# A change to a kernel

A Trainium2 kernel in raw Bass for eight cores. Each change is traced through the code before it is run; then its result is given, and at the end why.

## The inputs

From the reference program:

~~~python
kernel_name = 'mk_cond_resid_d2_seqx_r8_51d876'
~~~

The reference program's inputs, by name, type and shape, before any split over the cores:

~~~text
x: float32 [8, 128, 256]
cond_2048: float32 [8, 256]
L0_cond_Wq: float32 [128, 128]
L0_cond_Wo: float32 [128, 128]
L1_cond_ada_w: float32 [256, 1536]
L1_cond_ada_b: float32 [1536]
L1_cond_qkv_w: float32 [256, 6144]
L1_cond_qkv_b: float32 [6144]
L1_cond_out_w: float32 [2048, 256]
L1_cond_out_b: float32 [256]
L1_cond_ffn_w1: float32 [256, 1024]
L1_cond_ffn_b1: float32 [1024]
L1_cond_ffn_w2: float32 [1024, 256]
L1_cond_ffn_b2: float32 [256]
~~~

## The kernel

This version passes the check below.

~~~python
from contextlib import ExitStack
import concourse.bass as bass
from concourse import mybir
F32 = mybir.dt.float32
F32R = mybir.dt.float32r
ALU = mybir.AluOpType
ACT = mybir.ActivationFunctionType
AX = mybir.AxisListType
P = 128
CORES = 8
T = 256
D = 128
NH0, DK = 8, 16
NH1, DH = 16, 128
DIM, INNER, MLP = T, NH1 * DH, 4 * T
KT = DIM // P
NEG = 1e30
LN_EPS = 1e-6
HEAD_ROWS = 32
MASK_ROW = DK
MAX_ROW = DK + 1
TILES = 2
TILE_HEADS = NH0 // TILES
HALF_SCALE1 = float(DH) ** -0.25
ROW = 32
ROWS = P // ROW
PAIRS = NH1 // 2
HPG = 4
GROUPS = NH1 // HPG
MB = MLP // P
AT = 4
V_STEPS = (0, 3, 5)
V_RAW, V_RING = 3, 2
SPLIT_MB = MB - 2
FIRST_BUSY, LN_BUSY = 6, (2, 1)
X_IN, W_REP, ROLES = 0, T, T + TILES * P
FRONT = ROLES + 4
MASK, TEMB, ADA_B, QKV_B, B1 = 0, T, T + 2, T + 14, T + 62
TABLE = T + 70
def row_roles():
    import numpy as np
    t = np.zeros((P, 4), np.float32)
    for j in range(TILE_HEADS):
        o = j * HEAD_ROWS
        t[o:o + DK, 0] = DK ** -0.5
        t[o + MASK_ROW] = NEG, -NEG, 1.0, 1.0
        t[o + MAX_ROW] = 0.0, 1.0, 0.0, 1.0
    return t
def build_program(nc, front, table, rows, wo_t, ada_w, w_qk, w_v, w_out, w_1, w_2, out):
    ctx = ExitStack()
    with ctx:
        def sb(name, shape, dt=F32):
            return ctx.enter_context(nc.sbuf_tensor(name, shape, dt))
        semaphores = {}
        def s(name):
            if name not in semaphores:
                semaphores[name] = ctx.enter_context(nc.semaphore("s_" + name))
            return semaphores[name]
        head = sb("head", [P, FRONT])
        x_in = head[:, X_IN:X_IN + T]
        w_rep = head[:, W_REP:ROLES].rearrange("p (g n) -> p g n", g=TILES)
        w_q = head[:, W_REP:ROLES].rearrange("p (h r) -> p h r", r=HEAD_ROWS)[:, :, 0:DK]
        role = head[:, ROLES:ROLES + 4]
        tab = sb("tab", [P, TABLE])
        mask_bc = tab[:, MASK:MASK + T]
        row_b = sb("row_b", [P, 2, P])
        temb = tab[:, TEMB:TEMB + KT]
        qkv_b = tab[:, QKV_B:QKV_B + 3 * NH1]
        ident = sb("ident", [P, P])
        ada = sb("ada", [P, 3, KT, 2 * DIM])
        temb_wide = sb("temb_wide", [P, KT, ROW])
        mod_rows = sb("mod_rows", [P, 2, P])
        gate_rows = sb("gate_rows", [P, 2, P])
        mod = sb("mod", [P, 8])
        mod_b = sb("mod_b", [P, 8])
        gate_bc = sb("gate_bc", [P, 2, DIM])
        epsilon = sb("epsilon", [P, 1])
        stats = sb("stats", [P, 2, 6])
        moments = sb("moments", [P, 2, 2])
        power = sb("power", [P, 1])
        variance = sb("variance", [P, 2])
        rstd = sb("rstd", [P, 2])
        w_o = sb("w_o", [P, 2, 2, P])
        ones_c = sb("ones_c", [P, 2, 32])
        ones = nc.const_aps.tensor(1.0, [P, P], F32)
        left = sb("left", [P, TILES, T])
        right = sb("right", [P, TILES, T])
        key_mask = sb("key_mask", [P, T])
        left_max = sb("left_max", [P, TILES, T])
        max_cols = sb("max_cols", [P, TILES, 2, P])
        v_cols = sb("v_cols", [P, 2, NH0, 2, 32])
        inv_sum0 = sb("inv_sum0", [P, 2, P])
        context0 = sb("context0", [P, 2, P])
        xm = sb("xm", [P, DIM])
        exp0 = sb("exp0", [P, NH0, 2, T])
        w1 = exp0[:, 0:4, :, :].rearrange("p h k t -> p (h k t)").rearrange("p (k n) -> p k n", k=KT)
        w2 = exp0[:, 4:8, :, :].rearrange("p h k t -> p (h k t)").rearrange("p (m n) -> p m n", m=MB)
        wqk = sb("wqk", [P, PAIRS, KT, 4, DH])
        wv = sb("wv", [P, V_RAW, KT, HPG * DH])
        wv_h = sb("wv_h", [P, V_RING, KT, HPG * DH], F32R)
        wv_l = sb("wv_l", [P, V_RING, KT, HPG * DH], F32R)
        wo = sb("wo", [P, GROUPS, HPG, DIM])
        x1_h = sb("x1_h", [P, KT, D], F32R)
        x1_l = sb("x1_l", [P, KT, D], F32R)
        w2_h = sb("w2_h", [P, MB, DIM], F32R)
        w2_l = sb("w2_l", [P, MB, DIM], F32R)
        qk = sb("qk", [P, 2, 4, D])
        v_sb = sb("v_sb", [P, 2, HPG * DH])
        nmax1 = sb("nmax1", [P, 2, 2])
        qk_b = sb("qk_b", [P, 2 * NH1])
        sum1 = sb("sum1", [P, 2, 2])
        inv1 = sb("inv1", [P, 2, 2])
        x2 = sb("x2", [P, DIM])
        warm = sb("warm", [P, 4])
        xn = sb("xn", [P, DIM])
        x1 = sb("x1", [P, KT, D])
        x2_t = sb("x2_t", [P, KT, D])
        result = sb("result", [P, DIM])
        prob = sb("prob", [P, 2, 2, D])
        prob_t = sb("prob_t", [P, 2, 2 * D])
        at = sb("at", [P, AT, 2, D])
        x_gate = sb("x_gate", [P, DIM])
        x_base = sb("x_base", [P, DIM])
        hidden = sb("hidden", [P, MB, D])
        hidden_h = sb("hidden_h", [P, MB, D], F32R)
        hidden_l = sb("hidden_l", [P, MB, D], F32R)
        psum = ctx.enter_context(nc.psum_tensor("psum", [P, 8, 512], F32))
        banks = [psum[:, i, :] for i in range(8)]
        bank_z, bank_values, bank_warm = banks[4:6], banks[6], banks[7]
        bank_out0, bank_sums, bank_context = banks[0], (banks[1], banks[3]), (banks[2], banks[4])
        bank_rows, bank_mod, bank_gates = (banks[6], banks[3], banks[6]), (banks[6], banks[5]), [banks[i] for i in (3, 5, 7, 2)]
        bank_x1 = (banks[4], banks[1])
        bank_qk = (banks[6], banks[1])
        bank_v = banks[2]
        bank_s = banks[3:5]
        bank_t, bank_o = (banks[5], banks[6]), banks[7]
        bank_a = [banks[0]] * (PAIRS - 2) + [banks[1], banks[2]]
        bank_x2 = banks[3:5]
        bank_h = [banks[i] for i in (6, 1, 2, 5)]
        bank_f = banks[0]
        def three(pe, dst, ah, al, bh, bl, start, stop):
            pe.matmul(dst, al, bh, start=start, stop=False)
            pe.matmul(dst, ah, bl, start=False, stop=False)
            return pe.matmul(dst, ah, bh, start=False, stop=stop)
        def ln_moments(dve, l, src, ready, count):
            dve.wait_ge(ready, count)
            dve.bn_stats(stats[:, l, :], src).then_inc(s(f"ln_sums{l}"), 1)
            dve.wait_ge(s(f"ln_sums{l}"), 1)
            dve.bn_aggr(moments[:, l, :], stats[:, l, :]).then_inc(s(f"ln_moments{l}"), 1)
        def ln_rstd(pool, l):
            pool.wait_ge(s(f"ln_moments{l}"), 1)
            if l == 0:
                pool.wait_ge(s("powers"), 2)
            pool.tensor_tensor(variance[:, l:l + 1], moments[:, l, 1:2], epsilon[:, :], ALU.add).then_inc(s(f"ln_variance{l}"), 1)
            pool.wait_ge(s(f"ln_variance{l}"), 1)
            pool.tensor_tensor(rstd[:, l:l + 1], variance[:, l:l + 1], power[:, :], ALU.pow).then_inc(s(f"ln_rstd{l}"), 1)
        def ln_normal(dve, l, src):
            dve.wait_ge(s(f"ln_rstd{l}"), 1)
            for k in range(KT):
                half = slice(k * P, (k + 1) * P)
                dve.tensor_scalar(xn[:, half], src[:, half], moments[:, l, 0:1], rstd[:, l:l + 1],
                                  ALU.subtract, ALU.mult).then_inc(s(f"ln_normal{l}"), 1)
        def ln_turn(pe, l, bank):
            for k in range(KT):
                pe.wait_ge(s(f"ln_normal{l}"), k + 1)
                pe.transpose(bank[k][:, 0:P], xn[:, k * P:(k + 1) * P], ident[:, :]).then_inc(s(f"ln_turned{l}"), 1)
        def ln_modulate_act(act, l, k, bank, dst):
            act.wait_ge(s("modulation"), l + 1)
            act.wait_ge(s(f"ln_turned{l}"), k + 1)
            act.activation(dst[:, k, :], bank[k][:, 0:P], ACT.Identity, bias=mod[:, 4 * l + k:4 * l + k + 1],
                           scale=mod[:, 4 * l + 2 + k:4 * l + 3 + k]).then_inc(s(f"ln_modulated{l}_{k}"), 1)
        def ln_modulate_dve(dve, l, k, bank, dst):
            dve.wait_ge(s("modulation"), l + 1)
            dve.wait_ge(s(f"ln_turned{l}"), k + 1)
            dve.tensor_scalar(dst[:, k, :], bank[k][:, 0:P], mod[:, 4 * l + 2 + k:4 * l + 3 + k], mod[:, 4 * l + k:4 * l + k + 1],
                              ALU.mult, ALU.add).then_inc(s(f"ln_modulated{l}_{k}"), 1)
        blk = ctx.enter_context(nc.Block())
        @blk.sync
        def _(sp):
            def load_ada(part):
                sp.dma_start(ada[:, part, :, :].rearrange("p k n -> p (k n)"), ada_w[part]).then_inc(s(f"ld_ada{part}"), 16)
            def load_qk(p):
                sp.dma_start(wqk[:, p, :, :, :].rearrange("p k w n -> p (k w n)"), w_qk[p])\
                  .then_inc(s(f"ld_qk{p}"), 16)
            def load_chunk(what, g):
                if what == "v" and g >= V_RAW:
                    sp.wait_ge(s("wv_split"), 2 * (g - V_RAW + 1))
                dst = (wv[:, g % V_RAW, :, :] if what == "v" else wo[:, g, :, :]).rearrange("p a n -> p (a n)")
                sp.dma_start(dst, (w_v if what == "v" else w_out)[g]).then_inc(s(f"ld_{what}{g}"), 16)
            sp.dma_start(head[:, :], front).then_inc(s("ld_front"), 16)
            sp.dma_start(tab[:, :], table).then_inc(s("ld_table"), 16)
            sp.wait_ge(s("ld_front"), 16)
            load_ada(0)
            sp.dma_start(w_o[:, :, :, :], wo_t).then_inc(s("ld_w_o"), 16)
            load_qk(0)
            load_ada(1)
            load_qk(1)
            load_chunk("v", 0)
            sp.dma_start(row_b[:, :, :].rearrange("p a n -> p (a n)"), rows).then_inc(s("ld_rows"), 16)
            load_chunk("o", 0)
            load_qk(2)
            load_chunk("v", 1)
            load_qk(3)
            load_chunk("o", 1)
            load_qk(4)
            load_chunk("v", 2)
            load_ada(2)
            sp.wait_ge(s("weighed"), 2)
            sp.wait_ge(s("qk_biased"), 2)
            sp.dma_start(w2.rearrange("p m n -> p (m n)"), w_2).then_inc(s("ld_w2"), 16)
            sp.wait_ge(s("qk_biased"), 3)
            load_qk(5)
            load_chunk("o", 2)
            sp.wait_ge(s("qk_biased"), 4)
            load_qk(6)
            load_chunk("v", 3)
            sp.wait_ge(s("qk_biased"), 5)
            load_qk(7)
            load_chunk("o", 3)
            sp.wait_ge(s("qk_biased"), 6)
            sp.dma_start(w1.rearrange("p k n -> p (k n)"), w_1).then_inc(s("ld_w1"), 16)
            sp.wait_ge(s("result"), 1)
            sp.dma_start(out, result[:, :]).then_inc(s("stored"), 16)
            sp.wait_ge(s("stored"), 16)
        @blk.gpsimd
        def _(pool):
            pool.memset(ident[:, :], 0.0).then_inc(s("zeroed"), 1)
            pool.memset(ones_c[:, :, :], 0.0).then_inc(s("zeroed"), 1)
            pool.wait_ge(s("zeroed"), 2)
            pool.affine_select(out=ident[:, :], in_=ident[:, :], compare_op=ALU.not_equal, fill=1.0, base=0,
                               pattern=[[-1, P]], channel_multiplier=1).then_inc(s("constants"), 1)
            for a in range(2):
                pool.memset(ones_c[:, a, 16 * a:16 * a + 16], 1.0).then_inc(s("constants"), 1)
            pool.memset(max_cols[:, :, :, :], 0.0).then_inc(s("max_columns_zeroed"), 1)
            pool.memset(v_cols[:, :, :, :, :], 0.0).then_inc(s("value_columns_zeroed"), 1)
            pool.memset(epsilon[:, :], LN_EPS).then_inc(s("powers"), 1)
            pool.memset(power[:, :], -0.5).then_inc(s("powers"), 1)
            pool.wait_ge(s("ld_table"), 16)
            for l in range(2):
                last = pool.tensor_scalar(mod_b[:, 4 * l:4 * l + 4], tab[:, ADA_B + 6 * l:ADA_B + 6 * l + 4], 1.0, 0.0,
                                          ALU.mult, ALU.add)
            last.then_inc(s("mod_b_copied"), 1)
            pool.wait_ge(s("mod_b_copied"), 1)
            scales = mod_b[:, :].rearrange("p (l i) -> p l i", l=2)[:, :, 2:4]
            pool.tensor_scalar(scales, scales, 1.0, None, ALU.add).then_inc(s("mod_b"), 1)
            pool.tensor_scalar(temb_wide[:, :, :], temb[:, :].unsqueeze(2).to_broadcast([P, KT, ROW]), 1.0, None, ALU.mult)\
                .then_inc(s("temb_wide"), 1)
            pool.tensor_scalar(qk_b[:, :].rearrange("p (h w) -> p w h", w=2),
                               qkv_b[:, 0:2 * NH1].rearrange("p (w h) -> p w h", w=2), HALF_SCALE1, None, ALU.mult)                .then_inc(s("qk_bias"), 1)
            pool.wait_ge(s("rows_read"), 2)
            pool.tensor_tensor(gate_rows[:, 1, :], gate_rows[:, 0, :], row_b[:, 1, :], ALU.mult).then_inc(s("gate_bias_rows"), 1)
            def wv_low(g):
                for k in range(KT):
                    pool.wait_ge(s("wv_high"), 2 * g + k + 1)
                    pool.tensor_tensor(wv_l[:, g % V_RING, k, :], wv[:, g % V_RAW, k, :], wv_h[:, g % V_RING, k, :].bitcast(F32), ALU.subtract)\
                        .then_inc(s("wv_split"), 1)
            def gate_wo(g):
                pool.wait_ge(s(f"ld_o{g}"), 16)
                for i in range(2):
                    two = slice(2 * i, 2 * i + 2)
                    pool.tensor_tensor(wo[:, g, two, :], wo[:, g, two, :],
                                       gate_bc[:, 0, :].unsqueeze(1).to_broadcast([P, 2, DIM]), ALU.mult)\
                        .then_inc(s("weights_gated"), 1)
            def gate_w2(i):
                two = slice(2 * i, 2 * i + 2)
                pool.tensor_tensor(w2[:, two, :], w2[:, two, :], gate_bc[:, 1, :].unsqueeze(1).to_broadcast([P, 2, DIM]),
                                   ALU.mult).then_inc(s("w2_gated"), 1)
            ln_rstd(pool, 0)
            wv_low(0)
            pool.wait_ge(s("gates"), ROWS)
            gate_wo(0)
            wv_low(1)
            gate_wo(1)
            wv_low(2)
            pool.wait_ge(s("ld_w2"), 16)
            for i in range(MB // 2):
                gate_w2(i)
            gate_wo(2)
            wv_low(3)
            gate_wo(3)
            for i in range(SPLIT_MB // 2):
                two = slice(2 * i, 2 * i + 2)
                pool.wait_ge(s("w2_high"), i + 1)
                pool.tensor_tensor(w2_l[:, two, :], w2[:, two, :], w2_h[:, two, :].bitcast(F32), ALU.subtract)\
                    .then_inc(s("w2_split"), 1)
            ln_rstd(pool, 1)
            pool.wait_ge(s("ln_modulated1_0"), 1)
            pool.tensor_tensor(x_base[:, :], x_base[:, :], x2[:, :], ALU.add).then_inc(s("x_base"), 1)
        @blk.tensor
        def _(pe):
            def keep_busy(n, bank):
                for _ in range(n):
                    pe.matmul(bank[:, 0:P], ones, ones, start=True, stop=True)
            def keep_busy_in_strips(n, bank):
                for _ in range(n):
                    for j in range(ROWS):
                        pe.matmul(bank[ROW * j:ROW * (j + 1), 0:P], ones[:, 0:ROW], ones, start=True, stop=True)
            def queries(g):
                if g == 0:
                    pe.wait_ge(s("ld_front"), 16)
                pe.matmul(bank_z[g][:, 0:T], w_rep[:, g, :], x_in[:, :], start=True, stop=True).then_inc(s("queries"), 1)
            def values():
                for k in range(2):
                    mm = pe.matmul(bank_values[:, k * P:(k + 1) * P], x_in[:, k * P:(k + 1) * P], w_q,
                                   start=True, stop=True)
                mm.then_inc(s("values"), 1)
            def scores_qk(g):
                pe.wait_ge(s("left"), g + 1)
                pe.wait_ge(s("right"), g + 1)
                for k in range(2):
                    for j in range(TILE_HEADS):
                        o = HEAD_ROWS * j
                        if g == 1 and k == 0 and j == 2:
                            pe.wait_ge(s("value_columns"), 1)
                        mm = pe.matmul(banks[TILE_HEADS * g + j][:, k * T:(k + 1) * T],
                                       left[o:o + MAX_ROW, g, k * P:(k + 1) * P], right[o:o + MAX_ROW, g, :],
                                       start=True, stop=True)
                        if k == 1:
                            mm.then_inc(s("scores_q"), 1)
            def max_rows(g):
                pe.wait_ge(s("row_max"), TILE_HEADS * (g + 1))
                if g == 0:
                    pe.wait_ge(s("constants"), 3)
                for k in range(2):
                    mm = pe.transpose(banks[TILE_HEADS * g][:, k * P:(k + 1) * P], max_cols[:, g, k, :], ident[:, :])
                mm.then_inc(s("max_rows"), 1)
            def scores_kq(g):
                pe.wait_ge(s("left_with_max"), g + 1)
                for k in range(2):
                    for j in range(TILE_HEADS):
                        o = HEAD_ROWS * j
                        mm = pe.matmul(banks[TILE_HEADS * g + j][:, k * T:(k + 1) * T],
                                       right[o:o + MAX_ROW + 1, g, k * P:(k + 1) * P],
                                       left_max[o:o + MAX_ROW + 1, g, :], start=True, stop=True)
                        if k == 1:
                            mm.then_inc(s("scores_k"), 1)
            def rows_of(part, last=True):
                if part == 0:
                    pe.wait_ge(s("temb_wide"), 1)
                pe.wait_ge(s(f"ld_ada{part}"), 16)
                for k in range(KT):
                    for j in range(ROWS):
                        mm = pe.matmul(bank_rows[part][ROW * j:ROW * (j + 1), 0:P], temb_wide[:, k, :],
                                       ada[:, part, k, j * P:(j + 1) * P], start=(k == 0), stop=(last and k == KT - 1))
                if last:
                    mm.then_inc(s("rows"), 1)
            def gate_rows_of():
                rows_of(1, last=False)
                pe.wait_ge(s("ld_rows"), 16)
                for j in range(ROWS):
                    mm = pe.matmul(bank_rows[1][ROW * j:ROW * (j + 1), 0:P], ones[ROW * j:ROW * j + 1, 0:ROW],
                                   row_b[ROW * j:ROW * j + 1, 0, :], start=False, stop=True)
                mm.then_inc(s("rows"), 1)
            def turn_modulation(l):
                pe.wait_ge(s("rows_read"), 1 if l == 0 else 3)
                pe.transpose(bank_mod[l][:, 0:P], mod_rows[:, l, :], ident[:, :]).then_inc(s("modulation_turned"), 1)
            def spread():
                pe.wait_ge(s("rows_read"), 2)
                pe.wait_ge(s("gate_bias_rows"), 1)
                for a in range(2):
                    for j in range(ROWS):
                        mm = pe.matmul(bank_gates[j][:, a * P:(a + 1) * P], ones[ROW * j:ROW * j + 1, :],
                                       gate_rows[ROW * j:ROW * j + 1, a, :], start=True, stop=True)
                mm.then_inc(s("spread"), 1)
            def weigh(bank, a, k, columns):
                for half in range(2):
                    for j in range(4):
                        h = 4 * a + j
                        mm = pe.matmul(bank[32 * j:32 * j + 32, 0:P], columns(k, h, half),
                                       exp0[:, h, k, half * P:(half + 1) * P],
                                       start=(k == 0 and half == 0), stop=(k == 1 and half == 1))
                return mm
            def sums(a):
                for k in range(2):
                    pe.wait_ge(s("exps"), TILE_HEADS if a == 0 else TILE_HEADS + k + 1)
                    mm = weigh(bank_sums[a], a, k, lambda k, h, half: ones_c[:, half, :])
                mm.then_inc(s("summed"), 1)
            def context(a):
                for k in range(2):
                    mm = weigh(bank_context[a], a, k, lambda k, h, half: v_cols[:, k, h, half, :])
                mm.then_inc(s("weighed"), 1)
            def add_input():
                pe.wait_ge(s("exps"), 1)
                pe.matmul(bank_out0[:, 0:T], ident[:, :], x_in[:, :], start=True, stop=False)
            def project(a):
                pe.wait_ge(s("normalised"), a + 1)
                if a == 0:
                    pe.wait_ge(s("ld_w_o"), 16)
                for half in range(2):
                    mm = pe.matmul(bank_out0[:, half * P:(half + 1) * P], w_o[:, a, half, :], context0[:, a, :],
                                   start=False, stop=(a == 1 and half == 1))
                mm.then_inc(s("projected"), 1)
            def busy_after(h, bank, strips=0):
                pe.wait_ge(s("row_max"), h)
                keep_busy(2 - strips, bank)
                keep_busy_in_strips(strips, bank)
            keep_busy(FIRST_BUSY, bank_warm)
            for g in range(TILES):
                queries(g)
            values()
            scores_qk(0)
            scores_qk(1)
            for h in range(TILE_HEADS - 1):
                busy_after(h + 1, banks[h], (2, 2, 1)[h])
            max_rows(0)
            keep_busy(2, banks[1])
            scores_kq(0)
            busy_after(TILE_HEADS + 2, banks[TILE_HEADS + 1])
            max_rows(1)
            add_input()
            scores_kq(1)
            sums(0)
            context(0)
            sums(1)
            context(1)
            project(0)
            project(1)
            rows_of(0)
            gate_rows_of()
            turn_modulation(0)
            keep_busy(1, bank_warm)
            ln_turn(pe, 0, bank_x1)
            spread()
            def project_qk(p):
                pe.wait_ge(s(f"ld_qk{p}"), 16)
                if p >= 2:
                    pe.wait_ge(s("qk_biased"), p - 1)
                for w in range(4):
                    for k in range(KT):
                        mm = pe.matmul(bank_qk[p % 2][:, w * D:(w + 1) * D], wqk[:, p, k, w, :], x1[:, k, :],
                                       start=(k == 0), stop=(k == KT - 1))
                mm.then_inc(s("qk_products"), 1)
            def project_first_qk():
                pe.wait_ge(s("ld_qk0"), 16)
                for k in range(KT):
                    pe.wait_ge(s(f"ln_modulated0_{k}"), 1)
                    for w in range(4):
                        mm = pe.matmul(bank_qk[0][:, w * D:(w + 1) * D], wqk[:, 0, k, w, :], x1[:, k, :],
                                       start=(k == 0 and w == 0), stop=(k == KT - 1 and w == 3))
                mm.then_inc(s("qk_products"), 1)
            def project_v(g):
                if g:
                    pe.wait_ge(s("v_read"), g)
                pe.wait_ge(s("wv_split"), 2 * (g + 1))
                if g == 0:
                    pe.wait_ge(s("x1_split"), 1)
                    pe.wait_ge(s("residuals"), ROWS)
                for k in range(KT):
                    mm = three(pe, bank_v[:, :], x1_h[:, k, :], x1_l[:, k, :], wv_h[:, g % V_RING, k, :],
                               wv_l[:, g % V_RING, k, :], k == 0, k == KT - 1)
                mm.then_inc(s("v_products"), 1)
            def scores(p):
                if p >= 2:
                    pe.wait_ge(s("exps1"), p - 1)
                pe.wait_ge(s("qk_biased"), p + 1)
                if p == 0:
                    pe.wait_ge(s("residuals"), ROWS)
                for a in range(2):
                    mm = pe.matmul(bank_s[p % 2][:, a * D:(a + 1) * D], qk[:, p % 2, 2 * a, :], qk[:, p % 2, 2 * a + 1, :],
                                   start=True, stop=True)
                mm.then_inc(s("scores"), 1)
            def turn(p):
                pe.wait_ge(s("probs"), p + 1)
                if 1 <= p < PAIRS - 1:
                    pe.wait_ge(s("probs_t"), p)
                for a in range(2):
                    mm = pe.transpose(bank_t[p // (PAIRS - 1)][:, a * D:(a + 1) * D], prob[:, p % 2, a, :], ident[:, :])
                mm.then_inc(s("probs_turned"), 1)
            def attend(p):
                pe.wait_ge(s("probs_t"), p + 1)
                pe.wait_ge(s("v_read"), p // 2 + 1)
                if p == 0:
                    pe.wait_ge(s("layer0_kept"), 1)
                if 0 < p < PAIRS - 2:
                    pe.wait_ge(s("attention"), p)
                for a in range(2):
                    j = 2 * (p % 2) + a
                    mm = pe.matmul(bank_a[p][:, a * D:(a + 1) * D], v_sb[:, (p // 2) % 2, j * DH:(j + 1) * DH],
                                   prob_t[:, p % 2, a * D:(a + 1) * D], start=True, stop=True)
                mm.then_inc(s("attended"), 1)
            def out_project(p):
                pe.wait_ge(s("attention"), p + 1)
                pe.wait_ge(s("weights_gated"), p + 1)
                for a in range(2):
                    mm = pe.matmul(bank_o[:, 0:DIM], at[:, p % AT, a, :], wo[:, p // 2, 2 * (p % 2) + a, :],
                                   start=(p == 0 and a == 0), stop=(p == PAIRS - 1 and a == 1))
                mm.then_inc(s("out_products"), 1)
            project_first_qk()
            project_qk(1)
            scores(0)
            project_v(0)
            scores(1)
            for p in range(PAIRS - 2):
                project_qk(p + 2)
                turn(p)
                if p in V_STEPS:
                    project_v(1 + V_STEPS.index(p))
                else:
                    out_project(p - 1 - sum(v < p for v in V_STEPS[1:]))
                attend(p)
                scores(p + 2)
            turn(PAIRS - 2)
            out_project(PAIRS - 5)
            attend(PAIRS - 2)
            out_project(PAIRS - 4)
            turn(PAIRS - 1)
            out_project(PAIRS - 3)
            attend(PAIRS - 1)
            out_project(PAIRS - 2)
            out_project(PAIRS - 1)
            rows_of(2)
            turn_modulation(1)
            keep_busy(LN_BUSY[0], bank_h[1])
            ln_turn(pe, 1, bank_x2)
            keep_busy(LN_BUSY[1], bank_h[1])
            def first_ffn_in():
                pe.wait_ge(s("ld_w1"), 16)
                for k in range(KT):
                    pe.wait_ge(s(f"ln_modulated1_{k}"), 1)
                    for m in range(2):
                        mm = pe.matmul(bank_h[m][:, 0:D], w1[:, k, m * P:(m + 1) * P], x2_t[:, k, :],
                                       start=(k == 0), stop=(k == KT - 1))
                        if k == KT - 1:
                            mm.then_inc(s("hidden_products"), 1)
            def ffn_in(m):
                if m >= len(bank_h):
                    pe.wait_ge(s("hidden"), m - len(bank_h) + 1)
                for k in range(KT):
                    mm = pe.matmul(bank_h[m % len(bank_h)][:, 0:D], w1[:, k, m * P:(m + 1) * P], x2_t[:, k, :],
                                   start=(k == 0), stop=(k == KT - 1))
                mm.then_inc(s("hidden_products"), 1)
            def ffn_out(m):
                start, stop = m == 0, m == MB - 1
                if m < SPLIT_MB:
                    pe.wait_ge(s("w2_split"), m // 2 + 1)
                    pe.wait_ge(s("hidden_low"), m + 1)
                    three(pe, bank_f[:, 0:DIM], hidden_h[:, m, :], hidden_l[:, m, :], w2_h[:, m, :], w2_l[:, m, :],
                          start, stop)
                else:
                    pe.wait_ge(s("w2_gated"), m // 2 + 1)
                    pe.wait_ge(s("hidden"), m + 1)
                    mm = pe.matmul(bank_f[:, 0:DIM], hidden[:, m, :], w2[:, m, :], start=start, stop=stop)
                if m == MB - 1:
                    mm.then_inc(s("ffn_products"), 1)
            first_ffn_in()
            ffn_in(2)
            for m in range(MB):
                if m + 3 < MB:
                    ffn_in(m + 3)
                ffn_out(m)
        @blk.scalar
        def _(act):
            act.activation(warm[:, 0:1], ones[:, 0:1], ACT.Exp)
            act.wait_ge(s("ld_front"), 16)
            act.wait_ge(s("ld_table"), 16)
            act.activation(key_mask[:, :], mask_bc[:, :], ACT.Identity, bias=role[:, 1:2], scale=role[:, 0:1])\
               .then_inc(s("key_mask"), 1)
            def exponentials(h):
                act.wait_ge(s("scores_k"), h + 1)
                act.activation(exp0[:, h, :, :].rearrange("p k t -> p (k t)"), banks[h][:, :], ACT.Exp)\
                   .then_inc(s("exps"), 1)
            def value_columns():
                act.wait_ge(s("values"), 1)
                act.wait_ge(s("value_columns_zeroed"), 1)
                v = bank_values[:, 0:2 * P].rearrange("p (k h e) -> p k h e", k=2, h=NH0)
                for half in range(2):
                    for k in range(2):
                        last = act.activation(v_cols[:, k, :, half, 16 * half:16 * half + 16], v[:, k, :, :], ACT.Copy)
                last.then_inc(s("value_columns"), 1)
            value_columns()
            for h in range(TILE_HEADS):
                exponentials(h)
            for k in range(2):
                act.wait_ge(s("scores_k"), NH0)
                act.activation(exp0[:, TILE_HEADS:NH0, k, :], psum[:, TILE_HEADS:NH0, k * T:(k + 1) * T], ACT.Exp)\
                   .then_inc(s("exps"), 1)
            def read_rows(part, dst):
                act.wait_ge(s("rows"), part + 1)
                act.activation(dst, bank_rows[part][:, 0:P], ACT.Copy).then_inc(s("rows_read"), 1)
            for k in range(KT):
                act.wait_ge(s("ld_v0"), 16)
                act.activation(wv_h[:, 0, k, :], wv[:, 0, k, :], ACT.Copy).then_inc(s("wv_high"), 1)
            read_rows(0, mod_rows[:, 0, :])
            read_rows(1, gate_rows[:, 0, :])
            ln_modulate_act(act, 0, 0, bank_x1, x1)
            act.wait_ge(s("ln_normal0"), KT)
            act.activation(xm[:, :], bank_out0[:, 0:T], ACT.Copy).then_inc(s("layer0_kept"), 1)
            act.wait_ge(s("spread"), 1)
            for j in range(ROWS):
                act.activation(gate_bc[:, j // 2, j % 2 * P:(j % 2 + 1) * P], bank_gates[j][:, 0:P], ACT.Copy)\
                   .then_inc(s("gates"), 1)
            def softmax_exp(p):
                act.wait_ge(s("row_max1"), p + 1)
                if p >= 2:
                    act.wait_ge(s("probs_turned"), p - 1)
                    act.wait_ge(s("inverse_sums1"), p - 1)
                for a in range(2):
                    last = act.activation(prob[:, p % 2, a, :], bank_s[p % 2][:, a * D:(a + 1) * D], ACT.Exp,
                                          bias=nmax1[:, p % 2, a:a + 1], scale=1.0, accum_out=sum1[:, p % 2, a:a + 1])
                last.then_inc(s("exps1"), 1)
            def softmax_scale(p):
                act.wait_ge(s("inverse_sums1"), p + 1)
                for a in range(2):
                    last = act.activation(prob[:, p % 2, a, :], prob[:, p % 2, a, :], ACT.Copy, scale=inv1[:, p % 2, a:a + 1])
                last.then_inc(s("probs"), 1)
            def wv_high(g, k):
                act.wait_ge(s(f"ld_v{g}"), 16)
                if g >= V_RING:
                    act.wait_ge(s("v_products"), g - V_RING + 1)
                act.activation(wv_h[:, g % V_RING, k, :], wv[:, g % V_RAW, k, :], ACT.Copy).then_inc(s("wv_high"), 1)
            def w2_high(i):
                act.wait_ge(s("w2_gated"), i + 1)
                act.activation(w2_h[:, 2 * i:2 * i + 2, :], w2[:, 2 * i:2 * i + 2, :], ACT.Copy).then_inc(s("w2_high"), 1)
            def values_out(g):
                act.wait_ge(s("v_products"), g + 1)
                if g >= 2:
                    act.wait_ge(s("attended"), 2 * (g - 1))
                act.activation(v_sb[:, g % 2, :], bank_v[:, :], ACT.Copy).then_inc(s("v_read"), 1)
            def probs_out(p):
                act.wait_ge(s("probs_turned"), p + 1)
                if p >= 2:
                    act.wait_ge(s("attended"), p - 1)
                act.activation(prob_t[:, p % 2, :], bank_t[p // (PAIRS - 1)][:, 0:2 * D], ACT.Copy).then_inc(s("probs_t"), 1)
            wv_high(1, 0)
            wv_high(1, 1)
            softmax_exp(0)
            softmax_scale(0)
            values_out(0)
            softmax_exp(1)
            softmax_scale(1)
            for p in range(PAIRS - 2):
                probs_out(p)
                if p in V_STEPS:
                    values_out(1 + V_STEPS.index(p))
                if p in (0, 4):
                    for k in range(KT):
                        wv_high(2 + p // 4, k)
                if p == 2:
                    w2_high(0)
                    w2_high(1)
                if p == 3:
                    w2_high(2)
                if p == PAIRS - 3:
                    probs_out(PAIRS - 2)
                softmax_exp(p + 2)
                softmax_scale(p + 2)
            probs_out(PAIRS - 1)
            act.activation(warm[:, 1:2], nmax1[:, 0, 0:1], ACT.Gelu)
            read_rows(2, mod_rows[:, 1, :])
            ln_modulate_act(act, 1, 1, bank_x2, x2_t)
            for m in range(MB):
                act.wait_ge(s("hidden_products"), m + 1)
                act.activation(hidden[:, m, :], bank_h[m % len(bank_h)][:, 0:D], ACT.Gelu,
                               bias=tab[:, B1 + m:B1 + m + 1], scale=1.0).then_inc(s("hidden"), 1)
        @blk.vector
        def _(dve):
            def left_operand(g):
                dve.wait_ge(s("queries"), g + 1)
                dve.scalar_tensor_tensor(left[:, g, :], bank_z[g][:, 0:T], role[:, 2:3], mask_bc[:, :], ALU.add, ALU.mult)\
                   .then_inc(s("left"), 1)
            def right_operand(g):
                if g == 0:
                    dve.wait_ge(s("key_mask"), 1)
                dve.scalar_tensor_tensor(right[:, g, :], bank_z[g][:, 0:T], role[:, 3:4], key_mask[:, :], ALU.add, ALU.mult)\
                   .then_inc(s("right"), 1)
            def row_max(h):
                g, j = divmod(h, TILE_HEADS)
                if h == 0:
                    dve.wait_ge(s("max_columns_zeroed"), 1)
                dve.wait_ge(s("scores_q"), h + 1)
                dve.tensor_reduce(max_cols[:, g, :, HEAD_ROWS * j + MAX_ROW],
                                  banks[h][:, :].rearrange("p (k t) -> p k t", k=2), AX.X, ALU.max, negate=True)\
                   .then_inc(s("row_max"), 1)
            def left_with_max(g):
                dve.wait_ge(s("max_rows"), g + 1)
                dve.tensor_tensor(left_max[:, g, :], banks[TILE_HEADS * g][:, 0:T], left[:, g, :], ALU.add)\
                   .then_inc(s("left_with_max"), 1)
            def divide(a):
                dve.wait_ge(s("summed"), a + 1)
                dve.reciprocal(inv_sum0[:, a, :], bank_sums[a][:, 0:P]).then_inc(s("inverse_sums"), 1)
                dve.wait_ge(s("inverse_sums"), a + 1)
                dve.wait_ge(s("weighed"), a + 1)
                dve.tensor_tensor(context0[:, a, :], bank_context[a][:, 0:P], inv_sum0[:, a, :], ALU.mult)\
                   .then_inc(s("normalised"), 1)
            def modulation(l):
                dve.wait_ge(s("modulation_turned"), l + 1)
                if l == 0:
                    dve.wait_ge(s("mod_b"), 1)
                dve.tensor_tensor(mod[:, 4 * l:4 * l + 4], bank_mod[l][:, 0:P].rearrange("p (j r) -> p j r", j=ROWS)[:, :, 0],
                                  mod_b[:, 4 * l:4 * l + 4], ALU.add).then_inc(s("modulation"), 1)
            dve.wait_ge(s("ld_table"), 16)
            for g in range(TILES):
                left_operand(g)
                right_operand(g)
            for h in range(TILE_HEADS + 1):
                row_max(h)
            left_with_max(0)
            for h in range(TILE_HEADS + 1, NH0):
                row_max(h)
            left_with_max(1)
            divide(0)
            divide(1)
            ln_moments(dve, 0, bank_out0[:, 0:T], s("projected"), 2)
            ln_normal(dve, 0, bank_out0)
            modulation(0)
            ln_modulate_dve(dve, 0, 1, bank_x1, x1)
            def qk_biased(p):
                dve.wait_ge(s("qk_products"), p + 1)
                if p >= 2:
                    dve.wait_ge(s("scores"), p - 1)
                if p == 0:
                    dve.wait_ge(s("qk_bias"), 1)
                dve.scalar_tensor_tensor(qk[:, p % 2, :, :], bank_qk[p % 2][:, :].rearrange("p (w n) -> p w n", w=4), HALF_SCALE1,
                                         qk_b[:, 4 * p:4 * p + 4].unsqueeze(2).to_broadcast([P, 4, D]), ALU.mult, ALU.add)                   .then_inc(s("qk_biased"), 1)
            def softmax_max(p):
                dve.wait_ge(s("scores"), p + 1)
                if p >= 2:
                    dve.wait_ge(s("exps1"), p - 1)
                dve.tensor_reduce(nmax1[:, p % 2, :], bank_s[p % 2][:, 0:2 * D].rearrange("p (a t) -> p a t", a=2),
                                  AX.X, ALU.max, negate=True).then_inc(s("row_max1"), 1)
            def softmax_divide(p):
                dve.wait_ge(s("exps1"), p + 1)
                if p >= 2:
                    dve.wait_ge(s("probs"), p - 1)
                dve.reciprocal(inv1[:, p % 2, :], sum1[:, p % 2, :]).then_inc(s("inverse_sums1"), 1)
            def attention_biased(p):
                dve.wait_ge(s("attended"), p + 1)
                if p >= AT:
                    dve.wait_ge(s("out_products"), p - AT + 1)
                dve.tensor_tensor(at[:, p % AT, :, :], bank_a[p][:, 0:2 * D].rearrange("p (a n) -> p a n", a=2),
                                  qkv_b[:, 2 * NH1 + 2 * p:2 * NH1 + 2 * p + 2].unsqueeze(2).to_broadcast([P, 2, D]),
                                  ALU.add).then_inc(s("attention"), 1)
            def residuals():
                dve.wait_ge(s("layer0_kept"), 1)
                for j in range(ROWS):
                    half = slice(j % 2 * P, (j % 2 + 1) * P)
                    dve.wait_ge(s("gates"), j + 1)
                    dve.tensor_tensor((x_gate if j < 2 else x_base)[:, half], bank_gates[j][:, P:2 * P], xm[:, half], ALU.add)\
                       .then_inc(s("residuals"), 1)
            dve.wait_ge(s("ln_modulated0_0"), 1)
            dve.wait_ge(s("ln_modulated0_1"), 1)
            dve.tensor_copy(x1_h[:, :, :], x1[:, :, :]).then_inc(s("x1_high"), 1)
            dve.wait_ge(s("x1_high"), 1)
            dve.tensor_tensor(x1_l[:, :, :], x1[:, :, :], x1_h[:, :, :].bitcast(F32), ALU.subtract).then_inc(s("x1_split"), 1)
            qk_biased(0)
            residuals()
            qk_biased(1)
            softmax_max(0)
            softmax_divide(0)
            softmax_max(1)
            softmax_divide(1)
            qk_biased(2)
            for p in range(PAIRS - 2):
                if p:
                    qk_biased(p + 2)
                softmax_max(p + 2)
                attention_biased(p)
                softmax_divide(p + 2)
            attention_biased(PAIRS - 2)
            attention_biased(PAIRS - 1)
            dve.wait_ge(s("out_products"), PAIRS)
            dve.tensor_tensor(x2[:, :], bank_o[:, 0:DIM], x_gate[:, :], ALU.add).then_inc(s("attention_out"), 1)
            ln_moments(dve, 1, x2[:, :], s("attention_out"), 1)
            modulation(1)
            ln_normal(dve, 1, x2)
            ln_modulate_dve(dve, 1, 0, bank_x2, x2_t)
            for m in range(SPLIT_MB):
                dve.wait_ge(s("hidden"), m + 1)
                dve.tensor_copy(hidden_h[:, m, :], hidden[:, m, :]).then_inc(s("hidden_high"), 1)
                dve.wait_ge(s("hidden_high"), m + 1)
                dve.tensor_tensor(hidden_l[:, m, :], hidden[:, m, :], hidden_h[:, m, :].bitcast(F32), ALU.subtract)\
                   .then_inc(s("hidden_low"), 1)
            dve.wait_ge(s("ffn_products"), 1)
            dve.wait_ge(s("x_base"), 1)
            dve.tensor_tensor(result[:, :], bank_f[:, 0:DIM], x_base[:, :], ALU.add).then_inc(s("result"), 1)
def lay_out(inputs):
    import numpy as np
    c = np.ascontiguousarray
    i = {k: np.asarray(v) for k, v in inputs.items()}
    wq_t = i["L0_cond_Wq"].T
    rep = np.zeros((P, NH0, HEAD_ROWS), np.float32)
    rep[:, :, 0:DK] = wq_t.reshape(P, NH0, DK)
    wo_t = np.zeros((4, 2, DK, 2, 2, D), np.float32)
    for half in range(2):
        wo_t[:, half, :, :, half, :] = i["L0_cond_Wo"].T.reshape(2, 4, DK, D).transpose(1, 2, 0, 3)
    ada_w = i["L1_cond_ada_w"].reshape(KT, P, 6, DIM)[:, :, [0, 1, 2, 5, 3, 4]].reshape(KT, P, 3, 2 * DIM).transpose(2, 1, 0, 3)
    ada_w = ada_w.reshape(3, P, KT * 2 * DIM)
    qkv = i["L1_cond_qkv_w"].reshape(KT, P, 3, NH1, DH)
    w_qk = qkv[:, :, 0:2].reshape(KT, P, 2, PAIRS, 2, DH).transpose(3, 1, 0, 4, 2, 5).reshape(PAIRS, P, KT * 4 * DH)
    w_v = qkv[:, :, 2].reshape(KT, P, GROUPS, HPG * DH).transpose(2, 1, 0, 3).reshape(GROUPS, P, KT * HPG * DH)
    w_out = i["L1_cond_out_w"].reshape(GROUPS, HPG, DH, DIM).transpose(0, 2, 1, 3).reshape(GROUPS, P, HPG * DIM)
    shared = {
        "wo_t": wo_t.reshape(P, 2, 2, D),
        "ada_w": c(ada_w),
        "w_qk": c(w_qk), "w_v": c(w_v), "w_out": c(w_out),
        "w_1": c(i["L1_cond_ffn_w1"].reshape(KT, P, MLP).transpose(1, 0, 2).reshape(P, KT * MLP)),
        "w_2": c(i["L1_cond_ffn_w2"].reshape(MB, P, DIM).transpose(1, 0, 2).reshape(P, MB * DIM)),
        "rows": c(np.repeat(np.concatenate([i["L1_cond_ada_b"][2 * DIM:3 * DIM], i["L1_cond_ada_b"][5 * DIM:6 * DIM],
                                            i["L1_cond_out_b"], i["L1_cond_ffn_b2"]])
                            .reshape(2, ROWS, P).transpose(1, 0, 2).reshape(ROWS, 2 * P), ROW, axis=0)),
    }
    cores = []
    for b in range(CORES):
        front = np.concatenate([i["x"][b], rep.reshape(P, TILES * P), row_roles()], axis=1)
        table = np.concatenate([
            np.broadcast_to(i["cond_2048"][b], (P, T)), i["cond_2048"][b].reshape(KT, P).T,
            i["L1_cond_ada_b"].reshape(12, P).T, i["L1_cond_qkv_b"].reshape(3 * NH1, DH).T,
            i["L1_cond_ffn_b1"].reshape(MB, P).T], axis=1)
        cores.append({"front": c(front), "table": c(table), **shared})
    return cores
def kernel(**inputs):
    import numpy as np
    import concourse.bacc as bacc
    from concourse.bass_utils import run_bass_kernel_spmd
    nc = bacc.Bacc("TRN2", target_bir_lowering=False, num_devices=CORES)
    cores = lay_out(inputs)
    aps = {n: nc.dram_tensor(n + "_dram", a.shape, mybir.dt.from_np(a.dtype), kind="ExternalInput").ap()
           for n, a in cores[0].items()}
    aps["out"] = nc.dram_tensor("out_dram", (D, DIM), F32, kind="ExternalOutput").ap()
    build_program(nc, **aps)
    result = run_bass_kernel_spmd(nc, [{n + "_dram": a for n, a in core.items()} for core in cores],
                                  core_ids=list(range(CORES)))
    return np.stack([result.results[b]["out_dram"] for b in range(CORES)])
~~~

## The check

Each version is built for the chip and then run in the instruction-level simulator with its race detector on. The run must end, and the outputs must be finite and agree with the reference within bounds. A version can fail by a data race, a semaphore race, a deadlock, NaN or inf, wrong values, a read of memory that it has not written, or a refusal by the build. The simulator fills memory that was never written with NaN and refuses most reads of bytes that still belong to an earlier tile.

## Change 1, to the kernel above

~~~diff
--- before.py
+++ after.py
@@ -128,7 +128,7 @@
         banks = [psum[:, i, :] for i in range(8)]
         bank_z, bank_values, bank_warm = banks[4:6], banks[6], banks[7]
         bank_out0, bank_sums, bank_context = banks[0], (banks[1], banks[3]), (banks[2], banks[4])
-        bank_rows, bank_mod, bank_gates = (banks[6], banks[3], banks[6]), (banks[6], banks[5]), [banks[i] for i in (3, 5, 7, 2)]
+        bank_rows, bank_mod, bank_gates = (banks[1], banks[6], banks[6]), (banks[5], banks[5]), [banks[i] for i in (3, 5, 7, 2)]
         bank_x1 = (banks[4], banks[1])
         bank_qk = (banks[6], banks[1])
         bank_v = banks[2]
@@ -191,12 +191,12 @@
             sp.dma_start(tab[:, :], table).then_inc(s("ld_table"), 16)
             sp.wait_ge(s("ld_front"), 16)
             load_ada(0)
+            load_ada(1)
             sp.dma_start(w_o[:, :, :, :], wo_t).then_inc(s("ld_w_o"), 16)
+            sp.dma_start(row_b[:, :, :].rearrange("p a n -> p (a n)"), rows).then_inc(s("ld_rows"), 16)
             load_qk(0)
-            load_ada(1)
             load_qk(1)
             load_chunk("v", 0)
-            sp.dma_start(row_b[:, :, :].rearrange("p a n -> p (a n)"), rows).then_inc(s("ld_rows"), 16)
             load_chunk("o", 0)
             load_qk(2)
             load_chunk("v", 1)
@@ -247,7 +247,10 @@
                 .then_inc(s("temb_wide"), 1)
             pool.tensor_scalar(qk_b[:, :].rearrange("p (h w) -> p w h", w=2),
                                qkv_b[:, 0:2 * NH1].rearrange("p (w h) -> p w h", w=2), HALF_SCALE1, None, ALU.mult)                .then_inc(s("qk_bias"), 1)
+            pool.wait_ge(s("ld_rows"), 16)
             pool.wait_ge(s("rows_read"), 2)
+            pool.tensor_tensor(gate_rows[:, 0, :], gate_rows[:, 0, :], row_b[:, 0, :], ALU.add).then_inc(s("gate_bias_rows"), 1)
+            pool.wait_ge(s("gate_bias_rows"), 1)
             pool.tensor_tensor(gate_rows[:, 1, :], gate_rows[:, 0, :], row_b[:, 1, :], ALU.mult).then_inc(s("gate_bias_rows"), 1)
             def wv_low(g):
                 for k in range(KT):
@@ -326,6 +329,7 @@
                 mm.then_inc(s("max_rows"), 1)
             def scores_kq(g):
                 pe.wait_ge(s("left_with_max"), g + 1)
+                pe.wait_ge(s("rows_read"), g + 1)
                 for k in range(2):
                     for j in range(TILE_HEADS):
                         o = HEAD_ROWS * j
@@ -334,29 +338,25 @@
                                        left_max[o:o + MAX_ROW + 1, g, :], start=True, stop=True)
                         if k == 1:
                             mm.then_inc(s("scores_k"), 1)
-            def rows_of(part, last=True):
+            def rows_of(part):
                 if part == 0:
                     pe.wait_ge(s("temb_wide"), 1)
+                if part < 2:
+                    pe.wait_ge(s("row_max"), (2, 7)[part])
                 pe.wait_ge(s(f"ld_ada{part}"), 16)
                 for k in range(KT):
                     for j in range(ROWS):
                         mm = pe.matmul(bank_rows[part][ROW * j:ROW * (j + 1), 0:P], temb_wide[:, k, :],
-                                       ada[:, part, k, j * P:(j + 1) * P], start=(k == 0), stop=(last and k == KT - 1))
-                if last:
-                    mm.then_inc(s("rows"), 1)
-            def gate_rows_of():
-                rows_of(1, last=False)
-                pe.wait_ge(s("ld_rows"), 16)
-                for j in range(ROWS):
-                    mm = pe.matmul(bank_rows[1][ROW * j:ROW * (j + 1), 0:P], ones[ROW * j:ROW * j + 1, 0:ROW],
-                                   row_b[ROW * j:ROW * j + 1, 0, :], start=False, stop=True)
+                                       ada[:, part, k, j * P:(j + 1) * P], start=(k == 0), stop=(k == KT - 1))
                 mm.then_inc(s("rows"), 1)
             def turn_modulation(l):
+                if l == 0:
+                    pe.wait_ge(s("row_max"), 6)
                 pe.wait_ge(s("rows_read"), 1 if l == 0 else 3)
                 pe.transpose(bank_mod[l][:, 0:P], mod_rows[:, l, :], ident[:, :]).then_inc(s("modulation_turned"), 1)
             def spread():
                 pe.wait_ge(s("rows_read"), 2)
-                pe.wait_ge(s("gate_bias_rows"), 1)
+                pe.wait_ge(s("gate_bias_rows"), 2)
                 for a in range(2):
                     for j in range(ROWS):
                         mm = pe.matmul(bank_gates[j][:, a * P:(a + 1) * P], ones[ROW * j:ROW * j + 1, :],
@@ -400,12 +400,14 @@
             values()
             scores_qk(0)
             scores_qk(1)
-            for h in range(TILE_HEADS - 1):
-                busy_after(h + 1, banks[h], (2, 2, 1)[h])
+            busy_after(1, banks[0], 2)
+            rows_of(0)
+            busy_after(3, banks[2], 2)
             max_rows(0)
-            keep_busy(2, banks[1])
+            keep_busy(2, banks[3])
             scores_kq(0)
-            busy_after(TILE_HEADS + 2, banks[TILE_HEADS + 1])
+            turn_modulation(0)
+            rows_of(1)
             max_rows(1)
             add_input()
             scores_kq(1)
@@ -415,12 +417,9 @@
             context(1)
             project(0)
             project(1)
-            rows_of(0)
-            gate_rows_of()
-            turn_modulation(0)
-            keep_busy(1, bank_warm)
+            spread()
+            keep_busy(2, bank_qk[0])
             ln_turn(pe, 0, bank_x1)
-            spread()
             def project_qk(p):
                 pe.wait_ge(s(f"ld_qk{p}"), 16)
                 if p >= 2:
@@ -567,28 +566,30 @@
                     for k in range(2):
                         last = act.activation(v_cols[:, k, :, half, 16 * half:16 * half + 16], v[:, k, :, :], ACT.Copy)
                 last.then_inc(s("value_columns"), 1)
+            def read_rows(part, dst):
+                act.wait_ge(s("rows"), part + 1)
+                act.activation(dst, bank_rows[part][:, 0:P], ACT.Copy).then_inc(s("rows_read"), 1)
             value_columns()
-            for h in range(TILE_HEADS):
-                exponentials(h)
+            read_rows(0, mod_rows[:, 0, :])
+            exponentials(0)
+            exponentials(1)
+            read_rows(1, gate_rows[:, 0, :])
+            exponentials(2)
+            exponentials(3)
             for k in range(2):
                 act.wait_ge(s("scores_k"), NH0)
                 act.activation(exp0[:, TILE_HEADS:NH0, k, :], psum[:, TILE_HEADS:NH0, k * T:(k + 1) * T], ACT.Exp)\
                    .then_inc(s("exps"), 1)
-            def read_rows(part, dst):
-                act.wait_ge(s("rows"), part + 1)
-                act.activation(dst, bank_rows[part][:, 0:P], ACT.Copy).then_inc(s("rows_read"), 1)
             for k in range(KT):
                 act.wait_ge(s("ld_v0"), 16)
                 act.activation(wv_h[:, 0, k, :], wv[:, 0, k, :], ACT.Copy).then_inc(s("wv_high"), 1)
-            read_rows(0, mod_rows[:, 0, :])
-            read_rows(1, gate_rows[:, 0, :])
-            ln_modulate_act(act, 0, 0, bank_x1, x1)
-            act.wait_ge(s("ln_normal0"), KT)
+            act.wait_ge(s("projected"), 2)
             act.activation(xm[:, :], bank_out0[:, 0:T], ACT.Copy).then_inc(s("layer0_kept"), 1)
             act.wait_ge(s("spread"), 1)
             for j in range(ROWS):
                 act.activation(gate_bc[:, j // 2, j % 2 * P:(j % 2 + 1) * P], bank_gates[j][:, 0:P], ACT.Copy)\
                    .then_inc(s("gates"), 1)
+            ln_modulate_act(act, 0, 0, bank_x1, x1)
             def softmax_exp(p):
                 act.wait_ge(s("row_max1"), p + 1)
                 if p >= 2:
@@ -697,12 +698,12 @@
             left_with_max(0)
             for h in range(TILE_HEADS + 1, NH0):
                 row_max(h)
+            modulation(0)
             left_with_max(1)
             divide(0)
             divide(1)
             ln_moments(dve, 0, bank_out0[:, 0:T], s("projected"), 2)
             ln_normal(dve, 0, bank_out0)
-            modulation(0)
             ln_modulate_dve(dve, 0, 1, bank_x1, x1)
             def qk_biased(p):
                 dve.wait_ge(s("qk_products"), p + 1)
~~~

### Trace

1. Hunks in order.
 - Bank table: `bank_rows` goes from banks (6,3,6) to (1,6,6), `bank_mod` from (6,5) to (5,5).
 - SP: `load_ada(1)` and the `row_b` load are issued earlier.
 - Pool: waits `ld_rows`, adds `row_b[:, 0, :]` into `gate_rows[:, 0, :]`, and `gate_bias_rows` now reaches 2.
 - PE: `scores_kq` waits `rows_read`. `rows_of` loses `last` and gains `row_max` waits (2, 7). `gate_rows_of` goes. `turn_modulation(0)` waits `row_max` 6. `spread` waits `gate_bias_rows` 2.
 - PE order: `rows_of(0)`, `turn_modulation(0)` and `rows_of(1)` move into layer 0. `spread` goes before `ln_turn`, with `keep_busy(2, bank_qk[0])` between.
 - ACT: the two `read_rows` move among the exponentials. The `xm` copy waits `projected` 2 in place of `ln_normal0` KT. `ln_modulate_act` moves behind the gate copies.
 - DVE: `modulation(0)` moves before `left_with_max(1)`.

2. Bank 1 for `rows_of(0)`. Is head 1's score still unread? `scores_qk(0)` writes it, `row_max(1)` reads it and raises `row_max` to 2, and `rows_of(0)` waits for 2. ACT's `read_rows(0)` waits `rows` 1 and raises `rows_read` to 1. `scores_kq(0)` rewrites bank 1 behind `pe.wait_ge(s("rows_read"), g + 1)`, here 1. Closed. `start=(k == 0)` falls once per quadrant j, so no strip clears another's bits.

3. Fillers in layer 0. `busy_after(1, banks[0], 2)` gives zero full and two strip rounds after `row_max` 1, so bank 0 has been read. `busy_after(3, banks[2], 2)` waits for head 2's read. `keep_busy(2, banks[3])` follows `max_rows(0)`, which waits `row_max` 4, so head 3 has been read. The later score writes are on the same PE queue, which completes matmuls in order.

4. Bank 5 for `turn_modulation(0)`. Head 5 is released by `row_max` 6; `mod_rows` by `rows_read` 1; `ident` by `max_rows(0)`'s wait on `constants` 3. The reader is `modulation(0)`, behind `modulation_turned` 1 and `mod_b` 1. `scores_kq(1)` rewrites bank 5 after `left_with_max` 2, whose instruction stands behind `modulation(0)` on DVE's strict FIFO queue. Closed by that order.

5. Bank 6 for `rows_of(1)`. The value read was released by `value_columns` before head 6's score, and head 6's maximum is `row_max` 7, exactly the wait. `read_rows(1)` reads behind `rows` 2, and `scores_kq(1)` waits `rows_read` 2. Closed.

6. Is there a cycle? ACT runs `value_columns`, `read_rows(0)`, exp 0, exp 1, `read_rows(1)`, exp 2, exp 3. PE runs `rows_of(0)`, `max_rows(0)`, `scores_kq(0)`, `turn_modulation(0)`, `rows_of(1)`, `max_rows(1)`, `add_input`. `read_rows(0)` needs only `rows` 1. `scores_kq(0)` needs `left_with_max` 1, which DVE produces after row maximum 4, without any later PE work. `rows_of(1)` needs `row_max` 7, which stands before `modulation(0)` on DVE. `add_input` needs `exps` 1, which stands before `read_rows(1)`. Pool makes `temb_wide` and `mod_b` before it waits `rows_read` 2. SP's new order has no new wait. No cycle.

7. Gate bias values. `row_b` is chunk j repeated over 32 partitions, and each strip of `gate_rows[:, 0, :]` holds chunk j in all its 32 rows, so the elementwise sum equals the removed one-row matmul. The in-place add is SBUF only and legal for Pool. The product waits `gate_bias_rows` 1, and `spread` waits 2. ACT's write of `gate_rows` is covered by `rows_read` 2, and `row_b` by `ld_rows` 16. With `gate_rows_of` gone, PE's own `ld_rows` wait is no longer needed, because the chain through Pool covers it.

8. `spread` before `ln_turn`. Gate banks are 3, 5, 7, 2. Banks 3 and 2 were read by `divide`, before `normalised` 2, which `project(1)` waits for. Banks 5 and 7 were read by the last exponentials, `exps` 6, which `sums(1)` waits for. `keep_busy` uses bank 6, also exp-read. `ln_turn` uses banks 4 and 1, both read before `normalised` 2. Closed. `ln_modulate_act` after the gate copies only delays: `spread` does not depend on it, and DVE's `residuals` stand behind both.

9. Bank 0 and the changed ACT wait. ACT now runs `act.wait_ge(s("projected"), 2)` and then `act.activation(xm[:, :], bank_out0[:, 0:T], ACT.Copy)`. DVE runs `ln_moments(dve, 0, bank_out0[:, 0:T], s("projected"), 2)`, whose `bn_stats` reads the same 256 columns of all 128 partitions of bank 0. Both are released by the same increment of `project(1)`. Then `ln_normal(dve, 0, bank_out0)` reads bank 0 twice more, waiting only `ln_rstd0`. Does anything order the ACT copy against these three reads?

10. Candidates for that order. On ACT, nothing that stands before the copy, the two `read_rows`, the exponentials and `wv_high` behind `ld_v0` included, involves `ln_normal0`. On DVE, nothing before `ln_normal` waits `layer0_kept`; its first DVE wait is in `residuals`, after `ln_modulate_dve`. The removed `act.wait_ge(s("ln_normal0"), KT)` was the one edge that put the copy after DVE's last bank 0 read. So the copy is unordered with `bn_stats` and with `ln_normal`.

11. Does it matter, both being reads? The Trainium skill's PSUM page says that no two engines may access one bank and quadrant at once, ScalarE-read against VectorE-read included. Such pairs raise `PSUM_COLLISION` and colliding reads return wrong data. The code elsewhere separates such reads: `residuals` waits `gates` j + 1 before DVE reads a gate bank that ACT reads, and `softmax_exp` waits `row_max1`. Here the two reads can begin together, unless `ld_v0` holds ACT back, and even then no edge keeps them apart.

12. Remaining places. `bank_mod[1]` and `bank_rows[2]` stay banks 5 and 6, so the layer 1 path is as before; `turn_modulation(1)` waits `rows_read` 3. `layer0_kept` still precedes `attend(0)`'s write of bank 0, and DVE's bank 0 reads precede `ln_turned0` through PE. No counting fault appears.

13. Weighing. Banks 1, 5 and 6 are handed over properly, values match and no cycle exists. The one fault is bank 0: ACT's `xm` copy and DVE's `bn_stats`, both started by `projected` 2, with no edge between them. The forecast is a PSUM bank conflict reported as a data race; the remaining doubt is whether two reads are counted as one.

Verdict before the run: it fails with a data race (chance of passing: 14 in 100).

### Result

The version failed with a data race.

~~~text
PsumBankConflict: PSUM bank conflict (core 0): Activation READ(psum) and the earlier DVE READ(psum) both use PSUM bank 0, partitions 0-31, and nothing orders them: the earlier instruction is DVE instruction #20 and engine Activation is only synchronized with DVE instructions through #19.
Prior Instruction I-907 : DVE BNStats wait:S[s_projected]>=2 out=[dt.float32@stats_set:[[12, 128], [1, 6]]] in=[dt.float32@psum_set:[[4096, 128], [1, 256]]]  update:S[s_ln_sums0]++1
Current Instruction I-717 : ACT Activation wait:S[s_projected]>=2 out=[dt.float32@xm_set:[[256, 128], [1, 256]]] in=[dt.float32@psum_set:[[4096, 128], [1, 256]], 0, 1, 0] func=ActivationFunctionType.Copy  update:S[s_layer0_kept]++1
~~~

## Trying a fix

Steps 9 and 10 found this fault: I-717 is ACT's `xm` copy, I-907 is DVE's `bn_stats`, DVE instruction #20. Both wait `projected` 2 and read bank 0; ACT is synchronized only through #19. The two later reads in `ln_normal` need ordering as well.

~~~diff
--- before.py
+++ after.py
@@ -584,5 +584,5 @@
                 act.wait_ge(s("ld_v0"), 16)
                 act.activation(wv_h[:, 0, k, :], wv[:, 0, k, :], ACT.Copy).then_inc(s("wv_high"), 1)
-            act.wait_ge(s("projected"), 2)
+            act.wait_ge(s("ln_normal0"), KT)
             act.activation(xm[:, :], bank_out0[:, 0:T], ACT.Copy).then_inc(s("layer0_kept"), 1)
             act.wait_ge(s("spread"), 1)
~~~

`ln_normal0` reaches `KT` only after both normalising reads, which follow `bn_stats`, so all three DVE reads of bank 0 precede the copy. Those reads need Pool's `ln_rstd0`, whose waits on ACT are met by the earlier `read_rows`; no cycle arises. `attend(0)` still waits for `layer0_kept`. The moved gate copies, row banks and `spread` count out as ordered. The remaining risk is a second conflict hidden behind the first. Chance of passing: 93 in 100.

The patched version passed the check.

The pass confirms that `act.wait_ge(s("ln_normal0"), KT)` cures the fault and that no second one was hidden behind it; the patched version was not run on a chip. The patch gives up the copy's early start at `projected` 2, and the gate copies behind it wait too; the rest of the change stays. DVE's wait for `layer0_kept` before `ln_moments` would be another place, untested.

## Why change 1 failed

The deciding rule is on the Trainium skill's PSUM page: ScalarE and VectorE may not access one bank and quadrant at once, reads included. On a chip, overlapping reads would raise the error and could return wrong data. Before the change two things protected the copy: its own wait for `ln_normal0`, and `ln_modulate_act(act, 0, 0, bank_x1, x1)` in front of it, which waited for `modulation` 1 from behind `ln_normal` on DVE.

The trace in hindsight. The forecast before the first run was right. Steps 9 and 10 decided it, by finding that one increment releases both the copy and `bn_stats` and that no edge is left; step 11 supplied the rule.

Step 10 is wrong that the removed `ln_normal0` wait was the one edge: `ln_modulate_act`, then in front of the copy, waited for `modulation` 1, which DVE raised behind `ln_normal`. For the same reason step 8 is wrong that moving `ln_modulate_act` only delays, since the move, with that of `modulation(0)`, took an order away from the copy. Restoring the wait alone is enough, as the patched version shows.

Step 6's "row maximum 4" holds as a head index: `range(TILE_HEADS + 1)` issues five maxima, heads 0 to 4, before `left_with_max(0)`. There is no cycle there, since the fifth score comes from `scores_qk(1)`, earlier on PE.

The result settles step 13's doubt: two reads are counted as a conflict.

To carry over. When a wait that put one engine's PSUM read after another engine's reads is replaced by an earlier count, list every read of that bank released by the same count or following it, and require an edge between engines even when both only read.
